# A change to a kernel

A Trainium2 kernel in raw Bass. Each change is traced through the code before it is run; then its result is given, and at the end why.

## The inputs

From the reference program:

~~~python
kernel_name = 'mk_adj_resnorm_d1_adj_r2_84905f'
_drawn_inputs = setup_inputs
def setup_inputs(seed: int=0):
    np.random.seed(seed)
    _w = jnp.asarray
    def _rec_inputs():
        import jax
        import jax.numpy as jnp
        _gk = jax.random.key(seed)
        x = -0.0004776 + 1.001 * jax.random.normal(jax.random.fold_in(_gk, 1), (2048, 512), jnp.float32)
        _a = jax.random.bernoulli(jax.random.fold_in(_gk, 2), 0.00195312, (2048, 2048))
        _a = jnp.logical_or(_a, jnp.eye(2048, dtype=bool))
        _af = _a.astype(jnp.float32)
        adj = _af
        return (x, adj)
    x, adj = _rec_inputs()
    def _L0_gnn_setup():
        import jax, jax.numpy as jnp
        import numpy as np
        N, H, E, HEADS = (1500, 512, 10000, 8)
        DK = H // HEADS
        key = jax.random.key(seed)
        k1, k2, k3, k4 = jax.random.split(key, 4)
        inst_feature = jax.random.normal(k1, (N, H), dtype=jnp.float32)
        rel_pair_index = jax.random.randint(k2, (E, 2), 0, N, dtype=jnp.int64)
        agg = jnp.zeros((N, N), dtype=jnp.float32)
        agg = agg.at[rel_pair_index[:, 0], rel_pair_index[:, 1]].set(1.0)
        agg = agg.at[jnp.arange(N), jnp.arange(N)].set(1.0)
        std = float(np.sqrt(2.0 / (H + DK)))
        Wq = jax.random.normal(k3, (H, H), dtype=jnp.float32) * std
        Wk = jax.random.normal(k4, (H, H), dtype=jnp.float32) * std
        bq = jnp.zeros((H,), dtype=jnp.float32)
        bk = jnp.zeros((H,), dtype=jnp.float32)
        return {'inst_feature': inst_feature, 'aggregator_matrix': agg, 'rel_pair_index': rel_pair_index, 'Wq': Wq, 'bq': bq, 'Wk': Wk, 'bk': bk}
    _L0_gnn_all = _L0_gnn_setup()
    _L0_gnn_in = {k: v for k, v in _L0_gnn_all.items() if k in ('rel_pair_index', 'Wq', 'bq', 'Wk', 'bk')}
    del _L0_gnn_all
    return {'x': x, 'adj': adj, 'L0_gnn_rel_pair_index': _L0_gnn_in['rel_pair_index'], 'L0_gnn_Wq': _L0_gnn_in['Wq'], 'L0_gnn_bq': _L0_gnn_in['bq'], 'L0_gnn_Wk': _L0_gnn_in['Wk'], 'L0_gnn_bk': _L0_gnn_in['bk']}
def setup_inputs(seed=0):
    import zlib
    import numpy as np
    out = dict(_drawn_inputs(seed))
    spreads = {'L0_gnn_bq': (0.0, 2.0), 'L0_gnn_bk': (0.0, 2.0)}
    factors = {'L0_gnn_Wq': 57.049, 'L0_gnn_Wk': 76.9}
    for name, (base, spread) in spreads.items():
        noise = np.random.default_rng([zlib.crc32(name.encode()), seed]).standard_normal(out[name].shape)
        drawn = base * np.exp(spread * noise) if base else spread * noise
        out[name] = jnp.asarray(drawn.astype(out[name].dtype))
    for name, factor in factors.items():
        out[name] = (out[name] * factor).astype(out[name].dtype)
    return out
~~~

## The kernel

This version passes the check below. Parts that the changes do not touch are left out, as marked.

~~~python
import concourse.bass as bass
from concourse import mybir
from contextlib import ExitStack
class Chain:
    def __init__(self, engine, sem, base=0):
        self.engine, self.sem, self.base, self.n = engine, sem, base, 0
    def __call__(self, ins):
        self.n += 1
        ins.then_inc(self.sem, 1)
        self.engine.wait_ge(self.sem, self.base + self.n)
def gnn_attention_layernorm_kernel(
    nc: bass.Bass,
# ... lines 13 to 20 left out
):
# ... lines 22 to 25 left out
    P = 128
    N, H = x.shape
    T = N // P
    HT = H // P
# ... lines 30 to 33 left out
    EP = E // EC
# ... lines 35 to 38 left out
    LO = 2048.0
    PAST = float(2 * N * N)
    XG = 2
    XP = T // XG
    OG = 2
    MB = 2
    Q = 4
    TQ = T // Q
    SA, SB = 8, 16
    LOOP = (2, 8)
    LAST = T - OG
# ... lines 50 to 55 left out
    out_tiles = out.rearrange("(t p) h -> p t h", p=P)
    ax_tiles = ax_dram.rearrange("(t p) h -> p t h", p=P)
    ctx = ExitStack()
    with ctx:
        def sb(name, shape, dt=fp32):
            return ctx.enter_context(nc.sbuf_tensor(name, shape, dt))
# ... lines 62 to 66 left out
        before = sb("before", [P, P])
        after = sb("after", [P, P])
        ones = sb("ones", [P, P])
        iota_f = sb("iota_f", [P, P])
        iota16 = sb("iota16", [P, SB], fp16)
        slot0 = sb("slot0", [P, 1])
        chunk_lo = sb("chunk_lo", [P, CH])
# ... lines 74 to 80 stand in the diff
        xl = sb("xl", [P, T, H], fp16)
        adjf = sb("adjf", [P, 2, N])
        mask = sb("mask", [P, MB, N], fp16)
        maskT = sb("maskT", [P, 2, T, P], fp16)
        low_part = sb("low_part", [P, 2, H])
        ax = sb("ax", [P, T, H])
        wraw = ax[:, T - 2 * HT:T, :].rearrange("p (w o) i -> p w o i", w=2)
        count = sb("count", [P, T])
        wT = sb("wT", [P, 2, HT, H])
        bias = sb("bias", [P, 2, H])
# ... lines 91 to 121 left out
        split_i = sb("split_i", [P, 2], i32)
        split_f = sb("split_f", [P, 2])
        cols = sb("cols", [P, 24])
# ... lines 125 to 131 stand in the diff
        place_i = sb("place_i", [P, 1], i32)
        row_i = sb("row_i", [P, 1], i32)
        count_g = sb("count_g", [P, 1])
# ... lines 135 to 139 left out
        junk = sb("junk", [P, P])
        att1 = sb("att1", [P, HEADS])
        seg = sb("seg", [P, HEADS])
        hot_lo = sb("hot_lo", [P, P])
# ... lines 144 to 149 stand in the diff
        dlt = sb("dlt", [P, HEADS])
        pexp = sb("pexp", [P, HEADS])
        x0 = sb("x0", [P, HEADS])
# ... lines 153 to 155 left out
        mv1 = sb("mv1", [P, 2])
# ... lines 157 to 168 left out
        cc = sb("cc", [P, OG])
        dc = sb("dc", [P, OG])
        yb = sb("yb", [P, OG, H])
        yl = sb("yl", [P, OG, H])
# ... lines 173 to 179 left out
        shift = sb("shift", [P, OG])
        tp = [pb(f"tp{i}", [P, TQ, P]) for i in range(2)]
        hi_ps = [pb(f"hi_ps{i}", [P, H]) for i in range(2)]
# ... lines 183 to 189 stand in the diff
            act_sum_done offs_done nch_done
# ... lines 191 to 198 stand in the diff
            hotlo_done hotloT_done hotloT_copied mG_done dlt_done exp_done zspread_done z_done key2_done owner_in
            m_final row_exp_done d1_done scaled_done
            obj2_done obj2_rows_in rzG_done wL_done edge_mm_done edge_added hotlo3_done hotloT3_done hotloT3_copied
# ... lines 202 to 204 left out
        S = {n: ctx.enter_context(nc.semaphore(n)) for n in names}
# ... lines 206 to 216 left out
        def _(sp):
            def load_adj(t, b):
                if not isinstance(t, int) or t >= 2:
                    sp.wait_ge(S["mask_done"], t - 1)
                rows = adj[t * P:(t + 1) * P, :] if isinstance(t, int) else adj[bass.ds(t * P, P), :]
                sp.dma_start(adjf[:, b, :], rows).then_inc(S[f"adj_in{b}"], 16)
# ... lines 223 to 225 left out
            def store_ax(t, n):
                sp.wait_ge(S["ax_done"], t + n + 2)
                at = slice(t, t + n) if isinstance(t, int) else bass.ds(t, n)
                sp.dma_start(ax_tiles[:, at, :], ax[:, at, :]).then_inc(S["ax_out"], 16)
            def store_pair(t):
                number = t // OG
                sp.wait_ge(S["norm_done"], number + 2)
                at = slice(t, t + OG) if isinstance(t, int) else bass.ds(t, OG)
                sp.dma_start(out_tiles[:, at, :], yb[:, :, :]).then_inc(S["out_done"], 16)
                sp.wait_ge(S["out_done"], 16 * (number + 1))
                sp.nop().then_inc(S["yb_free"], 1)
            sp.dma_start(pr[0:EP], pairs.rearrange("(p c) w -> p c w", p=EP)).then_inc(S["pairs_in"], 16)
            load_adj(0, 0)
# ... lines 239 to 249 stand in the diff
                    load_adj(t + 4, i)
                if i == 0:
# ... lines 252 to 254 left out
            with sp.Fori(LOOP[0], LOOP[1] - 1, 2) as t0:
                for i in range(2):
                    step(t0 + i, i)
            for t in range(LOOP[1], T - 1):
                step(t, t % 2)
                if t == T - 3:
                    sp.wait_ge(S["mask_done"], T)
                    sp.dma_start(count_dram.rearrange("(p t) o -> p (t o)", p=P), count[:, :])\
                        .then_inc(S["count_out"], 16)
            store_ax(LAST, 1)
# ... lines 265 to 271 stand in the diff
                with sp.Fori(0, T // OG) as k:
                    sp.wait_ge(S["g_act_norm_done"], k + 2)
                    sp.wait_ge(S["g_dve_norm_done"], k + 2)
                    sp.dma_start(out_tiles[:, bass.ds(k * OG, OG), :],
                                 ax[:, bass.ds(k * OG, OG), :]).then_inc(S["g_out_done"], 16)
                sp.wait_ge(S["g_out_done"], 16 * (T // OG))
        @block.gpsimd
        def _(pool):
# ... lines 280 to 283 left out
            nc.gpsimd.memset(ones[:, :], 1.0).then_inc(S["const_pool"], 1)
            nc.gpsimd.iota(iota_f[:, :], [[1, P]], base=0, channel_multiplier=0,
                           allow_small_or_imprecise_dtypes=True).then_inc(S["const_pool"], 1)
            nc.gpsimd.iota(slot0[:, :], [[0, 1]], base=0, channel_multiplier=1,
                           allow_small_or_imprecise_dtypes=True).then_inc(S["const_pool"], 1)
            nc.gpsimd.iota(chunk_lo[:, :], [[P, CH]], base=0, channel_multiplier=0,
                           allow_small_or_imprecise_dtypes=True).then_inc(S["const_pool"], 1)
            pool.wait_ge(S["const_pool"], 4)
            nc.gpsimd.affine_select(out=ident[:, :], in_=ones[:, :], compare_op=ALU.is_equal, fill=0.0, base=0,
                                    pattern=[[-1, P]], channel_multiplier=1).then_inc(S["const_pool"], 1)
            nc.gpsimd.affine_select(out=offdiag[:, :], in_=ones[:, :], compare_op=ALU.not_equal, fill=0.0, base=0,
                                    pattern=[[-1, P]], channel_multiplier=1).then_inc(S["const_pool"], 1)
            nc.gpsimd.affine_select(out=before[:, :], in_=ones[:, :], compare_op=ALU.is_gt, fill=0.0, base=0,
                                    pattern=[[-1, P]], channel_multiplier=1).then_inc(S["const_pool"], 1)
            nc.gpsimd.affine_select(out=after[:, :], in_=ones[:, :], compare_op=ALU.is_gt, fill=0.0, base=0,
                                    pattern=[[1, P]], channel_multiplier=-1).then_inc(S["const_pool"], 1)
            nc.gpsimd.memset(pick_a[:, :, :], 0.0).then_inc(S["const_pool"], 1)
            for n in range(3):
                pool.wait_ge(S["const_pool"], 9 + n)
                nc.gpsimd.affine_select(out=pick_a[:, :, :], in_=pick_a[:, :, :], compare_op=ALU.not_equal, fill=1.0,
                                        base=-SA * n, pattern=[[-1, SA], [0, SB]], channel_multiplier=1)\
                    .then_inc(S["const_pool"], 1)
            nc.gpsimd.affine_select(out=pick_v[:, :], in_=ones[:, 0:3], compare_op=ALU.is_ge, fill=0.0, base=0,
                                    pattern=[[-SA, 3]], channel_multiplier=1).then_inc(S["const_pool"], 1)
            pool.wait_ge(S["const_pool"], 13)
            nc.gpsimd.affine_select(out=pick_v[:, :], in_=pick_v[:, :], compare_op=ALU.is_ge, fill=0.0, base=SA - 1,
                                    pattern=[[SA, 3]], channel_multiplier=-1).then_inc(S["const_pool"], 1)
# ... lines 311 to 314 left out
            rows(g[:, 0, :], x[:, :], si[:, 0:1], "f_sub_rows_in")
            rows(g[:, 1, :], x[:, :], si[:, 1:2], "f_obj_rows_in")
# ... lines 317 to 323 stand in the diff
                in_offset=bass.IndirectOffsetOnAxis(ap=si[:, 0:1], axis=0),
# ... lines 325 to 331 stand in the diff
            pool.wait_ge(S["nch_done"], 1)
            nch = pool.value_load(nch_i[0:1, 0:1], min_val=1, max_val=CH)
# ... lines 334 to 358 left out
        def _(act_e):
            a = nc.scalar
            act_e.wait_ge(S["const_dve"], 2)
            a.activation(plain_e0[:, :], self_col[:, :], ACT.Exp, scale=-1.0).then_inc(S["plain_done"], 1)
            a.activation(std[:, 0:1], self_col[:, :], ACT.Copy).then_inc(S["norm_done"], 1)
            a.activation(std[:, 1:2], self_col[:, :], ACT.Copy).then_inc(S["g_act_norm_done"], 1)
            def low_x(i):
                act_e.wait_ge(S["diff_done"], i + 1)
                a.activation(flat(xl[:, i * XG:(i + 1) * XG, :]), diff[:, 0, :], ACT.Copy, scale=LO)\
                    .then_inc(S["xl_done"], 1)
            def copy_quarter(t, b, q):
                act_e.wait_ge(S["tr_done"], Q * t + q + 1)
                a.activation(maskT[:, b, q * TQ:(q + 1) * TQ, :], tp[q % 2][:, :, :], ACT.Copy)\
                    .then_inc(S["copy_done"], 1)
            for i in range(XP):
                act_e.wait_ge(S[f"x_in{i}"], 16)
# ... lines 375 to 384 left out
            def low_out(t, b):
                act_e.wait_ge(S["mm_done"], t + 1)
                act_e.wait_ge(S["ax_done"], t + 1)
                a.activation(low_part[:, b, :], lo_ps[b][:, :], ACT.Copy, scale=1.0 / LO).then_inc(S["low_done"], 1)
            def scaled_x(t):
                number = t // OG
                act_e.wait_ge(S["cd_done"], number + 1)
                act_e.wait_ge(S["yb_free"], number + 1)
# ... lines 393 to 395 left out
            def std_of(t):
                act_e.wait_ge(S["var_done"], t // OG + 1)
                a.activation(std[:, :], mv[:, :, 1], ACT.Sqrt).then_inc(S["std_done"], 1)
            def normalise(t):
                act_e.wait_ge(S["norm_ready"], t // OG + 1)
                for i in range(OG):
                    last = a.activation(yb[:, i, :], yb[:, i, :], ACT.Identity, scale=rstd[:, i:i + 1],
                                        bias=shift[:, i:i + 1])
                last.then_inc(S["norm_done"], 1)
            def step(t, i, hooks={}):
                pair = not (isinstance(t, int) and t < OG)
                for q in range(Q):
                    if pair and (i, q) == (0, 1):
                        scaled_x(t - OG)
                    if pair and (i, q) == (1, 2):
                        normalise(t - OG - 1)
                    for hook in hooks.get(q, ()):
                        hook()
                    if not (isinstance(t, int) and t == T - 1):
# ... lines 415 to 426 stand in the diff
            def copy_weights(q):
                for n in range(2 * HT // Q * q, 2 * HT // Q * (q + 1)):
                    act_e.wait_ge(S["w_tr"], n + 1)
                    a.activation(wT[:, n // HT, n % HT, :], (ea, eb)[n % 2][:, :], ACT.Copy)\
                        .then_inc(S["w_copied"], 1)
            def copy_gathered(w, turn, k=""):
                tr, cp = (("subT_done", "subT_copied"), ("objT_done", "objT_copied"))[w]
                act_e.wait_ge(S[k + tr], turn)
                a.activation(gT[:, w, :, :].rearrange("p k e -> p (k e)"), (ea, eb)[w][:, :], ACT.Copy)\
                    .then_inc(S[k + cp], 1)
            def edge_exps():
                act_e.wait_ge(S["f_seg_done"], 1)
                a.activation(pexp[:, :], dlt[:, :], ACT.Exp).then_inc(S["f_exp_done"], 1)
                a.activation(x0[:, :], seg[:, :], ACT.Exp, scale=-1.0).then_inc(S["f_exp_done"], 1)
                a.activation(x1[:, :], seg[:, :], ACT.Exp, scale=-1.0, bias=self_col[:, 0:1])\
                    .then_inc(S["f_exp_done"], 1)
            step(0, 0)
            step(1, 1, {q: [lambda q=q: copy_weights(q)] for q in range(Q)})
            with act_e.Fori(LOOP[0], LOOP[1] - 1, 2) as t0:
                for i in range(2):
# ... lines 447 to 459 stand in the diff
                with act_e.Fori(0, nch) as c:
                    for w in range(2):
                        copy_gathered(w, c + 1)
                with act_e.Fori(0, nch) as c:
                    act_e.wait_ge(S["dlt_done"], c + 1)
                    a.activation(pexp[:, :], dlt[:, :], ACT.Exp).then_inc(S["exp_done"], 1)
                act_e.wait_ge(S["m_final"], 1)
                a.activation(e0[:, :, :], m_st[:, :, :], ACT.Exp, scale=-1.0).then_inc(S["row_exp_done"], 1)
                a.activation(e1[:, :, :], m_st[:, :, :], ACT.Exp, scale=-1.0,
                             bias=self_col[:, 0:1]).then_inc(S["row_exp_done"], 1)
                act_e.wait_ge(S["d1_done"], 1)
                with act_e.Fori(0, T) as t:
                    a.activation(xs[:, bass.ds(t, 1), :], xs[:, bass.ds(t, 1), :], ACT.Copy,
                                 scale=d1[:, bass.ds(t, 1)]).then_inc(S["scaled_done"], 1)
                with act_e.Fori(0, T // OG) as k:
                    act_e.wait_ge(S["g_var_done"], k + 1)
                    a.activation(std[:, :], mv[:, :, 1], ACT.Sqrt).then_inc(S["g_std_done"], 1)
                    act_e.wait_ge(S["g_norm_ready"], k + 1)
                    a.activation(tile_of(ax, k * OG), yb[:, 0, :], ACT.Identity, scale=rstd[:, 0:1],
                                 bias=shift[:, 0:1]).then_inc(S["g_act_norm_done"], 1)
        @block.tensor
        def _(pe):
            pe.wait_ge(S["const_dve"], 1)
            mm = nc.tensor.matmul
            def transposes(t, b, q):
                if q == 0:
                    pe.wait_ge(S["mask_done"], t + 1)
                if not (isinstance(t, int) and t == 0 and q < 2):
                    pe.wait_ge(S["copy_done"], Q * t + q - 1)
                for j in range(TQ):
                    k = q * TQ + j
                    last = mm(tp[q % 2][:, j, :], mask[:, b, k * P:(k + 1) * P], ident16[:, :], start=True, stop=True)
                last.then_inc(S["tr_done"], 1)
            def products(t, b, q):
                pe.wait_ge(S["copy_done"], Q * t + q + 1)
                if q == 0:
                    pe.wait_ge(S["ax_done"], t + 1)
                for j in range(q * TQ, (q + 1) * TQ):
# ... lines 498 to 500 left out
                    last = mm(lo_ps[b][:, :], maskT[:, b, j, :], xl[:, j, :], start=(j == 0), stop=(j == T - 1))
                if q == Q - 1:
                    last.then_inc(S["mm_done"], 1)
            def step(t, i, hooks={}):
                for q in range(Q):
                    for hook in hooks.get(q, ()):
                        hook()
                    if not (isinstance(t, int) and t == T - 1):
# ... lines 509 to 516 stand in the diff
                        last = nc.tensor.transpose((ea, eb)[n % 2][:, o * P:(o + 1) * P],
                                                   wraw[:, n // HT, o, (n % HT) * P:(n % HT + 1) * P], ident[:, :])
                    last.then_inc(S["w_tr"], 1)
            def slot_offsets():
                pe.wait_ge(S["act_sum_done"], 1)
                mm(eb[:, 0:1], after[0:EP, :], incl[0:EP, EC - 1:EC], start=True, stop=True)
                mm(eb[:, 1:2], ones[0:EP, :], incl[0:EP, EC - 1:EC], start=True, stop=True)\
                    .then_inc(S["offs_done"], 1)
            def compact(turn, k=""):
                pe.wait_ge(S[k + "hots_done"], turn)
                for n in range(EC):
                    last = mm(ea[0:3 * SA, 0:SB], hot_a[0:EP, n, :, :].rearrange("p v a -> p (v a)"),
                              hot_b[0:EP, n, :], start=(n == 0), stop=(n == EC - 1))
                last.then_inc(S[k + "compact_done"], 1)
# ... lines 531 to 534 left out
            def keys_across(turn, k=""):
                pe.wait_ge(S[k + "kb_done"], turn)
                for w in range(2):
                    last = nc.tensor.transpose(eb[:, w * P:(w + 1) * P], kb[:, w, :], ident[:, :])
                last.then_inc(S[k + "keyT_done"], 1)
            def gathered_across(w, turn, k=""):
# ... lines 541 to 543 left out
                for i in range(HT):
                    last = nc.tensor.transpose((ea, eb)[w][:, i * P:(i + 1) * P], g[:, w, i * P:(i + 1) * P],
                                               ident[:, :])
                last.then_inc(S[k + ("subT_done", "objT_done")[w]], 1)
            def project(w, turn, k=""):
                pe.wait_ge(S[k + ("subT_copied", "objT_copied")[w]], turn)
                for i in range(HT):
                    last = mm((ea, eb)[w][:, :], gT[:, w, i, :], wT[:, w, i, :], start=(i == 0), stop=(i == HT - 1))
                last.then_inc(S[k + ("q_done", "k_done")[w]], 1)
            def scores_across(turn, k=""):
                pe.wait_ge(S[k + "attB_done"], turn)
                for h in range(HEADS):
                    ps = (ea, eb)[h // 4]
                    last = nc.tensor.transpose(ps[:, (h % 4) * P:(h % 4 + 1) * P], attB[:, h, :], ident[:, :])
                last.then_inc(S[k + "attT_done"], 1)
            def edge_sums():
                pe.wait_ge(S["f_e9_done"], 1)
                mm(ea[:, 0:HEADS + 1], same[:, :], e9[:, :], start=True, stop=True).then_inc(S["f_z_done"], 1)
# ... lines 562 to 571 stand in the diff
                products(0, 0, q)
                if q >= Q - 2:
                    for n in range(2):
                        transposes(1, 1, 2 * (q - Q + 2) + n)
            step(1, 1, {q: [lambda q=q: transpose_weights(q)] for q in range(Q)})
            with pe.Fori(LOOP[0], LOOP[1] - 1, 2) as t0:
# ... lines 578 to 595 stand in the diff
                with pe.Fori(0, nch) as c:
                    compact(c + 1)
                    choose(c + 1)
# ... lines 599 to 607 left out
                with pe.Fori(0, nch) as c:
                    pe.wait_ge(S["hotlo_done"], c + 1)
                    nc.tensor.transpose(eb[:, 0:P], hot_lo[:, :], ident[:, :]).then_inc(S["hotloT_done"], 1)
# ... lines 611 to 616 left out
                with pe.Fori(0, nch) as c:
                    pe.wait_ge(S["hotlo3_done"], c + 1)
                    nc.tensor.transpose(eb[:, 0:P], hot_lo[:, :], ident[:, :]).then_inc(S["hotloT3_done"], 1)
# ... lines 620 to 624 left out
                    for t in range(T):
                        if t >= 2:
                            pe.wait_ge(S["edge_added"], c * T + t - 1)
                        mm((ea, eb)[t % 2][:, :], wL[:, t, :], g[:, 1, :], start=True, stop=True)\
                            .then_inc(S["edge_mm_done"], 1)
        @block.vector
        def _(dve):
            v = nc.vector
            setup = Chain(dve, S["dve_setup"])
            v.memset(self_col[:, :], SELF).then_inc(S["const_dve"], 1)
            v.memset(zeros[:, :], 0.0).then_inc(S["ax_done"], 2)
# ... lines 636 to 641 stand in the diff
            setup(v.scalar_tensor_tensor(out=keyf[0:EP], in0=prf[0:EP, :, 0], scalar=float(N), in1=prf[0:EP, :, 1],
                                         op0=ALU.mult, op1=ALU.add))
            v.tensor_copy(key_i[0:EP], keyf[0:EP]).then_inc(S["keys_done"], 1)
# ... lines 645 to 651 stand in the diff
                dve.wait_ge(S[f"adj_in{b}"], 8 * (t - b) + 16)
                diag = adjf[:, b, t * P:(t + 1) * P] if isinstance(t, int) else adjf[:, b, bass.ds(t * P, P)]
                link(v.tensor_tensor(diag, diag, offdiag[:, :], ALU.mult))
                if not isinstance(t, int) or t >= MB:
                    dve.wait_ge(S["tr_done"], Q * (t - MB + 1))
                n = count[:, t:t + 1] if isinstance(t, int) else count[:, bass.ds(t, 1)]
                v.tensor_scalar(mask[:, i % MB, :], adjf[:, b, :], 1.0, 0.0, ALU.is_equal, ALU.add, accum_out=n)\
                    .then_inc(S["mask_done"], 1)
            def sum_halves(t, b):
                dve.wait_ge(S["low_done"], t + 1)
                v.tensor_tensor(tile_of(ax, t), hi_ps[b][:, :], low_part[:, b, :], ALU.add)\
                    .then_inc(S["ax_done"], 1)
            PLAIN = 7
            def plain_weights(t, link):
                dve.wait_ge(S["mask_done"], t + OG)
                n = count[:, t:t + OG] if isinstance(t, int) else count[:, bass.ds(t, OG)]
                link(v.tensor_scalar(zc[:, :], n, plain_e0[:, 0:1], 1.0, ALU.mult, ALU.add))
                link(v.reciprocal(zc[:, :], zc[:, :]))
                v.tensor_scalar(cc[:, :], zc[:, :], plain_e0[:, 0:1], None, ALU.mult)
                v.tensor_scalar(dc[:, :], zc[:, :], 1.0, None, ALU.add).then_inc(S["cd_done"], 1)
            def plain_rows(t, link):
                dve.wait_ge(S["ax_done"], t + OG + 2)
# ... lines 674 to 686 left out
            def plain_scale(t, link):
                dve.wait_ge(S["std_done"], t // OG + 1)
                dve.wait_ge(S["norm_done"], t // OG + 1)
                link(v.reciprocal(rstd[:, :], std[:, :]))
                link(v.tensor_tensor(shift[:, :], mv[:, :, 0], rstd[:, :], ALU.mult))
                v.tensor_scalar(shift[:, :], shift[:, :], -1.0, None, ALU.mult).then_inc(S["norm_ready"], 1)
            def pair_chain(t, n):
                return Chain(dve, S["dve_plain"], t // OG * PLAIN + n)
            def step(t, i, hooks={}):
# ... lines 696 to 702 left out
                for hook in hooks.get("mid", ()):
                    hook()
                if pair and i == 0:
                    plain_rows(t - OG, pair_chain(t - OG, 2))
                if i == 1:
                    plain_weights(t - 1, pair_chain(t - 1, 0))
                for hook in hooks.get("sum", ()):
# ... lines 710 to 723 stand in the diff
                v.tensor_scalar(yl[:, i, :], yl[:, i, :], mvl[:, i, 0:1], stdl[:, i:i + 1], ALU.subtract, ALU.mult)\
                    .then_inc(S["l_norm_done"], 1)
            valid = se[:, 2:3]
            def one_hots(step_, k=""):
                step_(v.tensor_scalar(slot_c[0:EP], slot[0:EP], -1.0, float(P), ALU.max, ALU.min))
# ... lines 729 to 742 left out
            def locate(step_, turn, k=""):
# ... lines 744 to 756 left out
                v.tensor_copy(kb[:, :, :], wide(cols[:, 0:2], P)).then_inc(S[k + "kb_done"], 1)
            def repeats(step_, turn, k=""):
# ... lines 759 to 761 left out
                v.tensor_scalar(same[:, :], eb[:, P:2 * P], subv, None, ALU.is_equal).then_inc(S[k + "keyT_used"], 1)
# ... lines 763 to 767 left out
            def score(step_, turn, k=""):
                for w, done in enumerate(("q_done", "k_done")):
                    dve.wait_ge(S[k + done], turn)
                    ins = v.tensor_tensor(qk[:, w, :], (ea, eb)[w][:, :], bias[:, w, :], ALU.add)
                step_(ins)
                step_(v.tensor_tensor(qk[:, 2, :], qk[:, 0, :], qk[:, 1, :], ALU.mult))
                step_(v.tensor_reduce(att1[:, :], qk[:, 2, :].rearrange("p (h d) -> p h d", h=HEADS), AX.X, ALU.add))
                step_(v.tensor_scalar(att1[:, :], att1[:, :], DK ** -0.5, valid, ALU.mult, ALU.mult))
                v.tensor_copy(attB[:, :, :], wide(att1[:, :], P)).then_inc(S[k + "attB_done"], 1)
# ... lines 777 to 783 left out
            fast = Chain(dve, S["dve_fast"])
# ... lines 785 to 792 left out
            def make_slots():
# ... lines 794 to 798 left out
                fast(v.tensor_scalar(slot[0:EP], incl[0:EP], offs[0:EP, 0:1], None, ALU.add))
                v.tensor_copy(nch_i[:, :], nch_f[:, 1:2]).then_inc(S["nch_done"], 1)
                fast(v.tensor_tensor(slot[0:EP], slot[0:EP], act[0:EP], ALU.mult))
                fast(v.tensor_scalar(slot[0:EP], slot[0:EP], -1.0, None, ALU.add))
                one_hots(fast, f)
            def place_rows():
                locate(fast, 1, f)
                fast(v.scalar_tensor_tensor(out=place_f, in0=split_f[:, 1:2], scalar=float(T), in1=split_f[:, 0:1],
# ... lines 807 to 821 stand in the diff
                v.tensor_tensor(dlt[:, :], att1[:, :], seg[:, :], ALU.subtract).then_inc(S["f_seg_done"], 1)
                v.tensor_copy(e9[:, HEADS:HEADS + 1], uniq)
            def edge_weights():
                dve.wait_ge(S["f_exp_done"], 3)
                v.tensor_scalar(e9[:, 0:HEADS], pexp[:, :], uniq, None, ALU.mult).then_inc(S["f_e9_done"], 1)
            def row_weights():
# ... lines 828 to 834 left out
                fast(v.reciprocal(xz[:, :], xz[:, :]))
                fast(v.tensor_scalar(xz[:, :], xz[:, :], 1.0 / HEADS, None, ALU.mult))
                v.scalar_tensor_tensor(out=x0[:, :], in0=x0[:, :], scalar=1.0, in1=xz[:, :], op0=ALU.mult,
                                       op1=ALU.mult, accum_out=c_edge)
                v.scalar_tensor_tensor(out=x1[:, :], in0=x1[:, :], scalar=1.0, in1=xz[:, :], op0=ALU.mult,
                                       op1=ALU.mult, accum_out=d_edge)
                fast(v.scalar_tensor_tensor(out=dlt[:, :], in0=e9[:, 0:HEADS], scalar=1.0, in1=xz[:, :],
# ... lines 842 to 869 stand in the diff
                piece = slice(i * XG, (i + 1) * XG)
                dve.wait_ge(S["xh_done"], i + 1)
                if i >= 2:
                    dve.wait_ge(S["xl_done"], i - 1)
                ins = v.tensor_tensor(diff[:, i % 2, :], flat(xs[:, piece, :]), flat(xh[:, piece, :]), ALU.subtract)
# ... lines 875 to 882 left out
            dve.wait_ge(S["plain_done"], 1)
            step(0, 0)
            step(1, 1)
            with dve.Fori(LOOP[0], LOOP[1] - 1, 2) as t0:
                for i in range(2):
                    step(t0 + i, i)
            DVE_HOOKS = {
                8: {"sum": [find_active]},
# ... lines 891 to 912 stand in the diff
                return flat(col_all[:, bass.ds(c, 1), i:i + 1])
            def heads_of(tensor, c):
# ... lines 915 to 920 stand in the diff
                with dve.Fori(0, nch) as c:
                    step1 = Chain(dve, S["dve_scan"], c * STEPS1)
                    step1(v.tensor_scalar(slot[0:EP], slot[0:EP], -float(P), None, ALU.add))
# ... lines 924 to 950 left out
                v.tensor_copy(junk[:, 0:1], self_col[:, :]).then_inc(S["m_final"], 1)
# ... lines 952 to 954 left out
                with dve.Fori(0, nch) as c:
# ... lines 956 to 967 left out
                    v.tensor_copy(hot_loT[:, :], eb[:, 0:P]).then_inc(S["hotloT_copied"], 1)
# ... lines 969 to 1006 left out
                with dve.Fori(0, nch) as c:
# ... lines 1008 to 1013 left out
                    v.tensor_copy(hot_loT[:, :], eb[:, 0:P]).then_inc(S["hotloT3_copied"], 1)
# ... lines 1015 to 1078 left out
~~~

## The check

Each version is built for the chip and then run in the instruction-level simulator with its race detector on. The run must end, and the outputs must be finite and agree with the reference within bounds. A version can fail by a data race, a semaphore race, a deadlock, NaN or inf, wrong values, a read of memory that it has not written, or a refusal by the build. The simulator fills memory that was never written with NaN and refuses most reads of bytes that still belong to an earlier tile.

## Change 1, to the kernel above

~~~diff
--- before.py
+++ after.py
@@ -74,7 +74,6 @@
         self_col = sb("self_col", [P, 1])
         pick_a = sb("pick_a", [P, SA, SB])
         pick_v = sb("pick_v", [P, 3])
-        last_row = sb("last_row", [P, 1])
         plain_e0 = sb("plain_e0", [P, 1])
         xs = sb("xs", [P, T, H])
         xh = sb("xh", [P, T, H], fp16)
@@ -125,7 +124,7 @@
         keyv, subv, dup, cnt, rep, uniq = (cols[:, i:i + 1] for i in range(6))
         hiv, lov, objv, slotv, wcol, owned = (cols[:, i:i + 1] for i in range(6, 12))
         skey_f, k2, place_f, row_f, n_edge, c_edge = (cols[:, i:i + 1] for i in range(12, 18))
-        d_edge, var1, shift1, rstd1 = (cols[:, i:i + 1] for i in range(18, 22))
+        d_edge, one, var1, rstd1, early, shift1 = (cols[:, i:i + 1] for i in range(18, 24))
         skey_i = sb("skey_i", [P, 1], i32)
         slot_i = sb("slot_i", [P, 1], i32)
         obj_i = sb("obj_i", [P, 1], i32)
@@ -144,6 +143,10 @@
         hot_hi = sb("hot_hi", [P, T])
         hot_loT = sb("hot_loT", [P, P])
         last_hot = sb("last_hot", [P, P])
+        last_rep = sb("last_rep", [P, P])
+        last_w = sb("last_w", [P, P])
+        none = sb("none", [P, 1])
+        cdl = sb("cdl", [P, 3])
         spread = sb("spread", [P, T, HEADS + 1])
         spread8 = sb("spread8", [P, T, HEADS])
         e9 = sb("e9", [P, HEADS + 1])
@@ -183,7 +186,7 @@
         lo_ps = [pb(f"lo_ps{i}", [P, H]) for i in range(2)]
         ea = pb("ea", [P, H])
         eb = pb("eb", [P, H])
-        names = """pairs_in adj_in0 adj_in1 w_in bias_in const_pool const_dve plain_done
+        names = """pairs_in adj_in0 adj_in1 w_in0 w_in1 bias_in const_pool const_dve plain_done
             xh_done diff_done xl_done w_tr w_copied keys_done adjv_in
             mask_done tr_done copy_done mm_done low_done ax_done cd_done t1_done var_done std_done norm_ready
             norm_done yb_free out_done ax_out count_out
@@ -191,8 +194,8 @@
             f_hots_done f_compact_done f_picked_done f_chosen_done f_idx_done f_sub_rows_in f_obj_rows_in f_kb_done f_keyT_done f_keyT_used
             f_subT_done f_subT_copied f_objT_done f_objT_copied f_q_done f_k_done f_attB_done f_attT_done
             f_place_done f_count_in f_seg_done f_exp_done f_e9_done f_z_done f_sameW_done f_edges_done f_pre_done
-            f_lasthot_done f_ax_in f_axlast_done f_var_done f_std_done f_row_done f_row_out
-            l_t1_done l_var_done l_std_done l_norm_done l_out_done
+            f_ax_in f_var_done f_std_done f_shift_done f_row_done f_row_out
+            l_halves_done l_cols_done l_cd_done l_edges_done l_t1_done l_var_done l_std_done l_norm_done l_out0 l_out1
             hots_done compact_done picked_done chosen_done idx_done sub_rows_in obj_rows_in kb_done keyT_done keyT_used skey_done
             owner_out subT_done subT_copied objT_done objT_copied q_done k_done attB_done attT_done
             maxspread_done max_done
@@ -239,11 +242,14 @@
             for i in range(XP):
                 load_x(i)
             load_adj(1, 1)
+            load_adj(2, 0)
             for w, src in enumerate((Wq, Wk)):
-                sp.dma_start(wraw[:, w, :, :], src.rearrange("(o p) i -> p o i", p=P)).then_inc(S["w_in"], 16)
+                sp.dma_start(wraw[:, w, :, :], src.rearrange("(o p) i -> p o i", p=P)).then_inc(S[f"w_in{w}"], 16)
+                if w == 0:
+                    load_adj(3, 1)
             for w, src in enumerate((bq, bk)):
                 sp.dma_start(bias[:, w, :], src.partition_broadcast(P)).then_inc(S["bias_in"], 16)
-            for t in range(2, LOOP[0] + 4):
+            for t in range(4, LOOP[0] + 4):
                 load_adj(t, t % 2)
             def step(t, i):
                 if not isinstance(t, int) or t + 4 < T:
@@ -265,7 +271,9 @@
             store_pair(LAST - OG)
             for i in range(OG):
                 sp.wait_ge(S["l_norm_done"], i + 1)
-                sp.dma_start(out_tiles[:, LAST + i, :], yl[:, i, :]).then_inc(S["l_out_done"], 16)
+                sp.dma_start(out_tiles[:, LAST + i, :], yl[:, i, :]).then_inc(S[f"l_out{i}"], 16)
+            for i in range(OG):
+                sp.wait_ge(S[f"l_out{i}"], 16)
             sp.wait_ge(S["f_row_out"], 16)
             nch = sp.value_load(nch_i[0:1, 0:1], min_val=1, max_val=CH)
             with sp.If(nch > 1):
@@ -317,7 +325,6 @@
             pool.wait_ge(S["f_place_done"], 1)
             pool.wait_ge(S["count_out"], 16)
             rows(count_g[:, :], count_dram, place_i[:, :], "f_count_in")
-            pool.wait_ge(S["f_lasthot_done"], 1)
             pool.wait_ge(S["ax_out"], 16 * (LAST // OG + 1))
             pool.indirect_dma_start(
                 out=axg[:, :], out_offset=None, in_=ax_dram[:, :],
@@ -325,7 +332,7 @@
                 bounds_check=(T - 1) * P - 1, oob_is_err=False).then_inc(S["f_ax_in"], 16)
             pool.wait_ge(S["f_row_done"], 1)
             pool.wait_ge(S["out_done"], 16 * (LAST // OG))
-            pool.wait_ge(S["l_out_done"], 16 * OG)
+            pool.wait_ge(S["l_out0"], 16)
             pool.indirect_dma_start(
                 out=out[:, :], out_offset=bass.IndirectOffsetOnAxis(ap=row_i[:, :], axis=0), in_=g[:, 0, :],
                 in_offset=None, bounds_check=N - 1, oob_is_err=False).then_inc(S["f_row_out"], 16)
@@ -415,12 +422,16 @@
                         copy_quarter(t + 1, (i + 1) % 2, q)
                 if pair and i == 0:
                     std_of(t - OG)
+                for hook in hooks.get(Q, ()):
+                    hook()
                 low_out(t, i)
-            def scaled_last():
-                act_e.wait_ge(S["cd_done"], LAST // OG + 1)
-                for i in range(OG):
-                    a.activation(yl[:, i, :], xs[:, LAST + i, :], ACT.Copy, scale=dc[:, i:i + 1])\
-                        .then_inc(S["l_t1_done"], 1)
+            def scaled_last(i):
+                if i == 0:
+                    act_e.wait_ge(S["cd_done"], LAST // OG + 1)
+                else:
+                    act_e.wait_ge(S["l_cd_done"], 1)
+                a.activation(yl[:, i, :], xs[:, LAST + i, :], ACT.Copy, scale=(dc[:, 0:1], cdl[:, 1:2])[i])\
+                    .then_inc(S["l_t1_done"], 1)
             def std_last(i):
                 act_e.wait_ge(S["l_var_done"], i + 1)
                 a.activation(stdl[:, i:i + 1], mvl[:, i, 1:2], ACT.Sqrt).then_inc(S["l_std_done"], 1)
@@ -447,13 +458,19 @@
                     step(t0 + i, i)
             ACT_HOOKS = {
                 12: {1: [lambda: copy_gathered(0, 1, "f_")], 2: [lambda: copy_gathered(1, 1, "f_")]},
-                15: {1: [edge_exps], 3: [scaled_last, lambda: std_last(0)]},
+                13: {Q: [edge_exps]},
             }
-            for t in range(LOOP[1], T):
+            for t in range(LOOP[1], T - 1):
                 step(t, t % 2, ACT_HOOKS.get(t, {}))
-            std_last(1)
+            normalise(LAST - OG)
+            scaled_last(0)
+            scaled_last(1)
+            std_last(0)
             act_e.wait_ge(S["f_var_done"], 1)
             a.activation(rstd1, var1, ACT.Sqrt).then_inc(S["f_std_done"], 1)
+            act_e.wait_ge(S["f_shift_done"], 1)
+            a.activation(g[:, 0, :], g[:, 0, :], ACT.Identity, scale=rstd1, bias=shift1).then_inc(S["f_row_done"], 1)
+            std_last(1)
             act_e.wait_ge(S["nch_done"], 1)
             nch = act_e.value_load(nch_i[0:1, 0:1], min_val=1, max_val=CH)
             with act_e.If(nch > 1):
@@ -509,8 +526,8 @@
                         transposes(t + 1, (i + 1) % MB, q)
                     products(t, i % 2, q)
             def transpose_weights(q):
-                pe.wait_ge(S["w_in"], 32)
                 for n in range(2 * HT // Q * q, 2 * HT // Q * (q + 1)):
+                    pe.wait_ge(S[f"w_in{n // HT}"], 16)
                     if n >= 2:
                         pe.wait_ge(S["w_copied"], n - 1)
                     for o in range(HT):
@@ -562,10 +579,12 @@
             def edge_rows():
                 pe.wait_ge(S["f_sameW_done"], 1)
                 mm(eb[:, :], sameW, g[:, 1, :], start=True, stop=True).then_inc(S["f_edges_done"], 1)
-            def last_tile_rows():
-                pe.wait_ge(S["f_lasthot_done"], 1)
-                pe.wait_ge(S["ax_done"], T + 2)
-                mm(ea[:, :], last_hot[:, :], ax[:, T - 1, :], start=True, stop=True).then_inc(S["f_axlast_done"], 1)
+            def last_tile_columns():
+                pe.wait_ge(S["f_sameW_done"], 1)
+                mm(tp[0][:, 0, 0:3], last_rep[:, :], cols[:, 17:20], start=True, stop=True)\
+                    .then_inc(S["l_cols_done"], 1)
+            def last_tile_edges():
+                mm(ea[:, :], last_w[:, :], g[:, 1, :], start=True, stop=True).then_inc(S["l_edges_done"], 1)
             for q in range(Q):
                 transposes(0, 0, q)
             for q in range(Q):
@@ -578,18 +597,31 @@
                 for i in range(2):
                     step(t0 + i, i)
             f = "f_"
+            def last_products(half):
+                if half == 0:
+                    pe.wait_ge(S["copy_done"], Q * T)
+                    pe.wait_ge(S["ax_done"], T)
+                b = (T - 1) % 2
+                for j in range(T):
+                    last = mm((lo_ps, hi_ps)[half][b][:, :], maskT[:, b, j, :], (xl, xh)[half][:, j, :],
+                              start=(j == 0), stop=(j == T - 1))
+                last.then_inc(S["l_halves_done"], 1)
             PE_HOOKS = {
                 9: {1: [slot_offsets]},
                 10: {1: [lambda: compact(1, f)], 3: [lambda: choose(1, f)]},
                 11: {1: [lambda: keys_across(1, f)]},
                 12: {0: [lambda: gathered_across(0, 1, f)], 1: [lambda: gathered_across(1, 1, f)],
                      2: [lambda: project(0, 1, f)], 3: [lambda: project(1, 1, f)]},
-                14: {1: [lambda: scores_across(1, f)]},
-                15: {2: [edge_sums], 3: [edge_rows]},
+                13: {2: [lambda: scores_across(1, f)]},
+                14: {1: [edge_sums]},
             }
-            for t in range(LOOP[1], T):
+            for t in range(LOOP[1], T - 1):
                 step(t, t % 2, PE_HOOKS.get(t, {}))
-            last_tile_rows()
+            last_products(0)
+            last_tile_columns()
+            edge_rows()
+            last_tile_edges()
+            last_products(1)
             pe.wait_ge(S["nch_done"], 1)
             nch = pe.value_load(nch_i[0:1, 0:1], min_val=1, max_val=CH)
             with pe.If(nch > 1):
@@ -636,6 +668,7 @@
             v.memset(own_g[:, :], -1).then_inc(S["yb_free"], 1)
             v.memset(m_st[:, :, :], SELF).then_inc(S["g_dve_norm_done"], 1)
             v.memset(z_st[:, :, :], 0.0)
+            v.memset(one, 1.0)
             setup(v.memset(axg[:, :], 0.0))
             dve.wait_ge(S["pairs_in"], 16)
             setup(v.tensor_copy(prf[0:EP], pr[0:EP]))
@@ -645,7 +678,6 @@
             v.tensor_copy(so16[0:EP, :, 0:2], prf[0:EP])
             dve.wait_ge(S["const_pool"], 14)
             v.tensor_copy(iota16[:, :], iota_f[:, 0:SB])
-            v.tensor_scalar(last_row[:, :], slot0[:, :], float((T - 1) * P), None, ALU.add)
             v.tensor_copy(ident16[:, :], ident[:, :]).then_inc(S["const_dve"], 1)
             def make_mask(t, i, link):
                 b = i % 2
@@ -710,14 +742,37 @@
                     hook()
                 sum_halves(t, i)
             lastc = Chain(dve, S["dve_last"])
-            def last_rows(i):
-                dve.wait_ge(S["l_t1_done"], i + 1)
-                dve.wait_ge(S["ax_done"], LAST + i + 3)
-                lastc(v.scalar_tensor_tensor(out=yl[:, i, :], in0=ax[:, LAST + i, :], scalar=cc[:, i:i + 1],
-                                             in1=yl[:, i, :], op0=ALU.mult, op1=ALU.add))
+            def statistics_last(i):
                 lastc(v.bn_stats(stl[:, i, :], yl[:, i, :]))
                 lastc(v.bn_aggr(mvl[:, i, :], stl[:, i, :]))
                 v.tensor_scalar(mvl[:, i, 1:2], mvl[:, i, 1:2], EPS, None, ALU.add).then_inc(S["l_var_done"], 1)
+            def rows_before_last():
+                dve.wait_ge(S["l_t1_done"], 1)
+                dve.wait_ge(S["ax_done"], LAST + 3)
+                lastc(v.scalar_tensor_tensor(out=yl[:, 0, :], in0=ax[:, LAST, :], scalar=cc[:, 0:1],
+                                             in1=yl[:, 0, :], op0=ALU.mult, op1=ALU.add))
+                statistics_last(0)
+            def last_low_and_edges():
+                dve.wait_ge(S["l_t1_done"], 2)
+                dve.wait_ge(S["l_halves_done"], 1)
+                lastc(v.scalar_tensor_tensor(out=yl[:, 1, :], in0=lo_ps[(T - 1) % 2][:, :], scalar=cdl[:, 2:3],
+                                             in1=yl[:, 1, :], op0=ALU.mult, op1=ALU.add))
+                dve.wait_ge(S["l_edges_done"], 1)
+                lastc(v.tensor_tensor(yl[:, 1, :], yl[:, 1, :], ea[:, :], ALU.add))
+            def last_high():
+                dve.wait_ge(S["l_halves_done"], 2)
+                lastc(v.scalar_tensor_tensor(out=yl[:, 1, :], in0=hi_ps[(T - 1) % 2][:, :], scalar=cdl[:, 0:1],
+                                             in1=yl[:, 1, :], op0=ALU.mult, op1=ALU.add))
+                statistics_last(1)
+            def last_columns():
+                dve.wait_ge(S["l_cols_done"], 1)
+                lastc(v.tensor_scalar(none[:, :], tp[0][:, 0, 2:3], -1.0, 1.0, ALU.mult, ALU.add))
+                v.scalar_tensor_tensor(out=cdl[:, 0:1], in0=cc[:, 1:2], scalar=none[:, :], in1=tp[0][:, 0, 0:1],
+                                       op0=ALU.mult, op1=ALU.add)
+                v.scalar_tensor_tensor(out=cdl[:, 1:2], in0=dc[:, 1:2], scalar=none[:, :], in1=tp[0][:, 0, 1:2],
+                                       op0=ALU.mult, op1=ALU.add).then_inc(S["l_cd_done"], 1)
+                dve.wait_ge(S["l_cd_done"], 1)
+                lastc(v.tensor_scalar(cdl[:, 2:3], cdl[:, 0:1], 1.0 / LO, None, ALU.mult))
             def last_norm(i):
                 dve.wait_ge(S["l_std_done"], i + 1)
                 lastc(v.reciprocal(stdl[:, i:i + 1], stdl[:, i:i + 1]))
@@ -807,15 +862,13 @@
                                             op0=ALU.mult, op1=ALU.add))
                 v.tensor_copy(place_i[:, :], place_f).then_inc(S["f_place_done"], 1)
             def find_repeats():
-                dve.wait_ge(S["f_keyT_done"], 1)
-                find_last()
                 repeats(fast, 1, f)
-                fast(v.tensor_scalar(row_f, rep, -PAST, PAST, ALU.mult, ALU.add))
+                v.tensor_scalar(last_hot[:, :], iota_f[:, :], float((T - 1) * P), subv, ALU.add, ALU.is_equal)
+                fast(v.tensor_scalar(early, subv, float((T - 1) * P), rep, ALU.is_lt, ALU.mult))
+                v.tensor_scalar(last_rep[:, :], last_hot[:, :], rep, None, ALU.mult)
+                fast(v.tensor_scalar(row_f, early, -PAST, PAST, ALU.mult, ALU.add))
                 fast(v.tensor_tensor(row_f, row_f, se[:, 0:1], ALU.add))
                 fast(v.tensor_copy(row_i[:, :], row_f))
-            def find_last():
-                v.tensor_scalar(last_hot[:, :], eb[:, P:2 * P], last_row[:, :], None, ALU.is_equal)\
-                    .then_inc(S["f_lasthot_done"], 1)
             def row_maximum():
                 largest(fast, 1, f)
                 fast(v.tensor_scalar(seg[:, :], seg[:, :], SELF, None, ALU.max))
@@ -842,28 +895,24 @@
                                             op0=ALU.mult, op1=ALU.mult, accum_out=wcol))
                 v.tensor_scalar(d_edge, d_edge, 1.0, None, ALU.add)
                 fast(v.tensor_scalar(wcol, wcol, c_edge, uniq, ALU.subtract, ALU.mult))
+                v.tensor_scalar(last_w[:, :], last_hot[:, :], wcol, None, ALU.mult)
                 v.tensor_scalar(sameW, same[:, :], wcol, None, ALU.mult).then_inc(S["f_sameW_done"], 1)
             def rows_but_ax():
                 dve.wait_ge(S["f_edges_done"], 1)
                 v.scalar_tensor_tensor(out=g[:, 0, :], in0=g[:, 0, :], scalar=d_edge, in1=eb[:, :],
                                        op0=ALU.mult, op1=ALU.add).then_inc(S["f_pre_done"], 1)
-            def rows_but_last():
+            def finish_rows():
                 dve.wait_ge(S["f_pre_done"], 1)
                 dve.wait_ge(S["f_ax_in"], 16)
                 fast(v.scalar_tensor_tensor(out=g[:, 0, :], in0=axg[:, :], scalar=c_edge, in1=g[:, 0, :],
                                             op0=ALU.mult, op1=ALU.add))
-            def finish_rows():
-                dve.wait_ge(S["f_axlast_done"], 1)
-                fast(v.scalar_tensor_tensor(out=g[:, 0, :], in0=ea[:, :], scalar=c_edge, in1=g[:, 0, :],
-                                            op0=ALU.mult, op1=ALU.add))
                 fast(v.bn_stats(st1[:, :], g[:, 0, :]))
                 fast(v.bn_aggr(mv1[:, :], st1[:, :]))
                 v.tensor_scalar(var1, mv1[:, 1:2], EPS, None, ALU.add).then_inc(S["f_var_done"], 1)
-            def norm_rows():
+            def row_shifts():
                 dve.wait_ge(S["f_std_done"], 1)
                 fast(v.reciprocal(rstd1, rstd1))
-                v.tensor_scalar(g[:, 0, :], g[:, 0, :], mv1[:, 0:1], rstd1, ALU.subtract, ALU.mult)\
-                    .then_inc(S["f_row_done"], 1)
+                v.tensor_scalar(shift1, mv1[:, 0:1], rstd1, -1.0, ALU.mult, ALU.mult).then_inc(S["f_shift_done"], 1)
             tile = Chain(dve, S["dve_tile"])
             make_mask(0, 0, tile)
             for i in range(XP):
@@ -891,22 +940,26 @@
                 9: {"sum": [make_slots]},
                 10: {"mid": [lambda: pick(1, f)], "sum": [place_rows]},
                 11: {"sum": [find_repeats]},
-                13: {"sum": [lambda: score(fast, 1, f)]},
-                14: {"sum": [row_maximum]},
-                15: {"first": [edge_weights], "sum": [lambda: last_rows(0), row_weights, rows_but_ax]},
+                13: {"first": [lambda: score(fast, 1, f)], "sum": [row_maximum]},
+                14: {"first": [edge_weights], "sum": [row_weights]},
             }
-            for t in range(LOOP[1], T):
+            for t in range(LOOP[1], T - 1):
                 if t == LOOP[1]:
                     dve.wait_ge(S["w_copied"], 2 * HT)
                 if t == 11:
                     dve.wait_ge(S["bias_in"], 32)
                 step(t, t % 2, DVE_HOOKS.get(t, {}))
-            last_rows(1)
-            rows_but_last()
+            plain_scale(LAST - OG, pair_chain(LAST - OG, 5))
+            plain_weights(LAST, pair_chain(LAST, 0))
+            last_columns()
+            rows_but_ax()
+            rows_before_last()
+            last_low_and_edges()
             last_norm(0)
             finish_rows()
+            row_shifts()
+            last_high()
             last_norm(1)
-            norm_rows()
             dve.wait_ge(S["f_row_out"], 16)
             nch = dve.value_load(nch_i[0:1, 0:1], min_val=1, max_val=CH)
             def column(c, i):
@@ -915,6 +968,8 @@
                 return flat(tensor[:, bass.ds(c, 1), :])
             with dve.If(nch > 1):
                 start = Chain(dve, S["dve_flags"])
+                start(v.tensor_scalar(low_part[:, 1, :], lo_ps[(T - 1) % 2][:, :], 1.0 / LO, None, ALU.mult))
+                start(v.tensor_tensor(ax[:, T - 1, :], hi_ps[(T - 1) % 2][:, :], low_part[:, 1, :], ALU.add))
                 start(v.tensor_copy(slotv, slot0[:, :]))
                 start(v.tensor_scalar(slot[0:EP], slot[0:EP], float(P), None, ALU.add))
                 STEPS1 = 28
~~~

### Trace

1. Hunks in order.
- SBUF: `last_row` removed; `last_rep`, `last_w` [P,P], `none` [P,1], `cdl` [P,3] added. `cols` 18 to 23 become d_edge, one, var1, rstd1, early, shift1.
- Semaphores: `w_in`, `l_out_done`, `f_lasthot_done`, `f_axlast_done` go; `w_in0/1`, `l_out0/1`, `f_shift_done`, `l_halves/cols/cd/edges_done` come.
- SP: adj tiles 2 and 3 load around Wq; last stores get a semaphore each.
- Pool: one wait removed; the scatter waits `l_out0` only.
- ACT: loop ends at T-2; edge_exps in step 13 at hook Q; new tail; the row normalise moves here.
- PE: loop ends at T-2; `last_products`, `last_tile_columns`, `last_tile_edges`; hooks one or two steps earlier.
- DVE: tile 15 is combined from PSUM with per-row coefficients; `find_last` gone; new tail; the nch>1 branch rebuilds ax tile 15.

2. Startup. Does `load_adj(3, 1)` before Wk close a cycle? It waits `mask_done` >= 2. Mask 1 comes from the DVE's loop over the x pieces, ahead of its step 0, which needs adj tile 1 and x, both issued earlier. `load_adj(2, 0)` waits 1, from `make_mask(0, 0, tile)`. Then Wk and the biases are issued, and `range(4, 6)` continues. PE waits `w_in0` for n 0 to 3 and `w_in1` for n 4 to 7, each with one DMA of 16. Adjacency counts hold: tile 2 waits 8*2+16 = 32 on adj_in0. Closed.

3. Edge pipeline order. DVE step 13 "first" runs score, which needs q_done and k_done from PE step 12. PE step 13 q=2 `scores_across` needs attB_done from that. DVE step 13 "sum" row_maximum needs attT_done. ACT step 13 at Q runs edge_exps after f_seg_done, then low_out(13), which lets `sum_halves(13)` finish. DVE step 14 "first" edge_weights needs f_exp_done 3; PE step 14 q=1 edge_sums needs f_e9_done; DVE step 14 "sum" row_weights follows. Each wait points backwards.

4. Does row_weights, now in step 14, starve on the count gather? SP issues `count_out` at t = 13 after mask_done 16. Mask 15 is made in the DVE's step 13, ahead of step 14's sum hook (the exact lines are left out). The pool gather waits f_place_done from step 10. No cycle.

5. Plain chain. Step 15 formerly held the scale of pair 12 and the weights of pair 14. The tail calls `plain_scale(12, pair_chain(12, 5))`, base 6*7+5 = 47 with 2 links to 49, then `plain_weights(14, ...)`, base 49. The numbering is continuous. ACT `normalise(12)` waits norm_ready 7; `store_pair(12)` waits norm_done 8, which is 1 initial plus 7 pairs. Store of ax tile 14 waits 17 = 2 + 15 sums. These close.

6. PE tail. `last_products(0)` waits copy_done 64, so all quarters of tile 15 are in maskT[1] and both tp banks have been read. It waits ax_done 16, so tile 13's halves in lo_ps[1] and hi_ps[1] were consumed. `last_tile_columns` writes tp[0] after that copy wait and after f_sameW_done. Its moving operand `cols[:, 17:20]` is c_edge, d_edge, one: `v.memset(one, 1.0)` at setup, and the other two before sameW's increment on the in-order DVE queue. Could a NaN slot spread through the matmul? wcol already carries c_edge for every slot into edge_rows, so c_edge is finite in the passing kernel; d_edge has the same inputs plus 1.

7. Is ea free for `last_tile_edges`? Its last reader is row_weights, ahead of f_sameW_done, which edge_rows waited for. eb likewise was read by row_maximum. DVE reads of lo_ps[1], eb and ea overlap PE writes only to other banks: tp, hi, lo, ea, eb are eight separate one-bank tensors. The PSUM page of the Trainium skill says different banks run clean. Closed.

8. Values. `last_hot[e, r]` = (r + 1920 == sub_e), now slot by row, the orientation a stationary operand needs. tp columns give c_edge, d_edge and 1 for a row with a representative, else 0. `none` = 1 - flag, so cdl0 = cc or c_edge, cdl1 = dc or d_edge (which already has +1). Row = x*cdl1 + lo*cdl0/LO + hi*cdl0 + last_w^T g1. That equals the old gathered formula d_edge*x + eb + c_edge*ax. Agreement holds.

9. Same-engine reads. cc and dc are last written in plain_weights without a DVE wait; the `none` instruction is chained, and its completion follows theirs in the strict FIFO before cdl reads them. cdl0 is guarded by the wait on `l_cd_done`. last_hot is covered by the chained `early` before last_rep. last_w precedes sameW's increment. Each new STT or tensor_tensor has at most one PSUM tensor input.

10. Tail handshakes. ACT: scaled_last(0), scaled_last(1) after l_cd_done, std_last(0), row sqrt, row Identity after f_shift_done, std_last(1). DVE: last_columns (PE l_cols_done), rows_but_ax, rows_before_last, low and edges (l_t1_done 2, l_halves 1, l_edges), last_norm(0), finish_rows, row_shifts (f_std_done), last_high, last_norm(1). Walking them together, no wait needs a later partner. rstd1 is inverted and chained before shift1, and ACT reads both after f_shift_done. g[:,0] is rewritten by ACT after bn_stats, ordered by f_var_done.

11. Pool scatter. The pool now waits `l_out0` only, so the l_out1 store of tile 15 may be in flight. Can they touch the same rows? `early` is zero for sub >= 1920, so row_f gains PAST and the bounds check N-1 drops it. Real destinations are rows 0 to 1919, covered by out_done 16*7 and l_out0. Bytes are disjoint. If the detector charged the whole `out[:, :]` to the indirect DMA it would see an overlap; the Trainium skill does not say. SP waits both l_out semaphores before finishing.

12. The ax gather needs no tile 15: bounds `(T - 1) * P - 1`, and axg is zeroed, so last-tile slots stay finite and are dropped by the scatter.

13. nch>1 branch: ax tile 15 is rebuilt from the banks with chained steps. ax_done now stops at 17; a left-out wait for 18 there would hang. About 20 random hits among 10,000 should be active, so nch is 1 and the branch is skipped.

14. Space grows by about 1 KiB per partition; the total cannot be formed, with lines left out. No removed name has a remaining printed use.

15. Forecast: a pass. The riskiest access is the scatter beside the l_out1 store, closed by `fast(v.tensor_scalar(early, subv, float((T - 1) * P), rep, ALU.is_lt, ALU.mult))`. The residual risk is a range-based race report on `out`.

Verdict before the run: it passes the check (chance of passing: 72 in 100).

### Result

The version passed the check.

## Why change 1 passed

A near version failed with a semaphore race:

~~~text
SemaphoreRace: SP (I-171) increments semaphore 174:l_out_done from 16 to 32 and is not ordered after Pool (I-499)'s wait for it >= 16, which can be met by SP (I-169) (incremented it to 16) and also by this update: on hardware the wait may pass after either.
~~~

From that version to this one (the hunks that bear on the fault; 11 others are left out):

~~~diff
--- before.py
+++ after.py
@@ -195,6 +195,6 @@
             f_subT_done f_subT_copied f_objT_done f_objT_copied f_q_done f_k_done f_attB_done f_attT_done
             f_place_done f_count_in f_seg_done f_exp_done f_e9_done f_z_done f_sameW_done f_edges_done f_pre_done
-            f_ax_in f_var_done f_std_done f_row_done f_row_out
-            l_cols_done l_cd_done l_edges_done l_t1_done l_var_done l_std_done l_norm_done l_out_done
+            f_ax_in f_var_done f_std_done f_shift_done f_row_done f_row_out
+            l_halves_done l_cols_done l_cd_done l_edges_done l_t1_done l_var_done l_std_done l_norm_done l_out0 l_out1
             hots_done compact_done picked_done chosen_done idx_done sub_rows_in obj_rows_in kb_done keyT_done keyT_used skey_done
             owner_out subT_done subT_copied objT_done objT_copied q_done k_done attB_done attT_done
@@ -272,6 +272,7 @@
             for i in range(OG):
                 sp.wait_ge(S["l_norm_done"], i + 1)
-                sp.dma_start(out_tiles[:, LAST + i, :], yl[:, i, :]).then_inc(S["l_out_done"], 16)
-            sp.wait_ge(S["l_out_done"], 16 * OG)
+                sp.dma_start(out_tiles[:, LAST + i, :], yl[:, i, :]).then_inc(S[f"l_out{i}"], 16)
+            for i in range(OG):
+                sp.wait_ge(S[f"l_out{i}"], 16)
             sp.wait_ge(S["f_row_out"], 16)
             nch = sp.value_load(nch_i[0:1, 0:1], min_val=1, max_val=CH)
@@ -332,5 +333,5 @@
             pool.wait_ge(S["f_row_done"], 1)
             pool.wait_ge(S["out_done"], 16 * (LAST // OG))
-            pool.wait_ge(S["l_out_done"], 16)
+            pool.wait_ge(S["l_out0"], 16)
             pool.indirect_dma_start(
                 out=out[:, :], out_offset=bass.IndirectOffsetOnAxis(ap=row_i[:, :], axis=0), in_=g[:, 0, :],
~~~

The place most easily broken is the Pool's row scatter, which now starts without waiting for tile 15's store. Two things keep it right.

The first is the wait. `pool.wait_ge(S["l_out0"], 16)` names a semaphore that only tile 14's store increments, through `S[f"l_out{i}"]`. The near version put both last stores on `l_out_done` and waited there for 16. The message names the three: SP I-169 takes it to 16, SP I-171 takes it to 32, and Pool I-499's wait can be met by either. The DMA skill page states the same hazard: two DMAs in flight on one semaphore can fill a count before the first has landed. The scatter could then be overwritten by a late tile 14 store (that outcome not run). The kernel before change 1 also shared `l_out_done`, but its Pool waited for `16 * OG`, which only both stores reach.

The second is the addresses. `early` is zero when `subv` is at least 1920, so `row_f` gains `PAST` and `bounds_check=N - 1` drops the row. Tiles 0 to 13 are covered by `out_done` at 112, tile 14 by `l_out0`. Tile 15 gets its edge terms through `cdl` and `last_w`.

On a chip. No chip run of this version is shown, and a pass in the simulator leaves that open.

The trace in hindsight. The forecast was right. Step 11 decided it by addresses, but it never asked which increments can meet the Pool's wait; steps 1 and 11 name the separate semaphores without saying why the stores need one each.

One line of step 1's summary is wrong: the PE hooks did not all move one or two steps earlier. `scores_across` and `edge_sums` move one step earlier, and `edge_rows` moves from step 15 into the tail after the loop.

Steps 4, 7 and 13 rest partly on left-out lines: the mask order, the last readers of `ea` and `eb`, and which pairs are active. The result settles step 11's doubt about a range-based report on `out`. It does not settle step 8's last-tile edge path: `rel_pair_index` is drawn below 1500, so no edge reaches row 1920 in these inputs, and the cut by `early` at row 1920 is not exercised either. Nor does it settle step 13's skipped branch if `nch` is 1.

To carry over. When a wait is relaxed to cover only the first of two DMAs in flight, check that the second cannot increment the semaphore it waits on, unless that increment is ordered after the wait or after the increments the wait counts, and that the rows no longer waited for are excluded from the later write.
